# A change to a kernel

A Trainium2 kernel in Tile for eight cores. Each change is traced through the code before it is run; then its result is given, and at the end why.

## The inputs

From the reference program:

~~~python
kernel_name = 'mk_recurrent_d2_jaxref_r4_41cfc6'
~~~

The reference program's inputs, by name, type and shape, before any split over the cores:

~~~text
L0_attn_x: bfloat16 [4, 1024, 256]
L0_attn_qkv_w: bfloat16 [256, 768]
L0_attn_qkv_b: bfloat16 [768]
L0_attn_proj_w: bfloat16 [256, 256]
L0_attn_proj_b: bfloat16 [256]
L0_attn_rel_bias: bfloat16 [127, 16]
L0_ffn_w_router: bfloat16 [256, 32]
L0_ffn_w_gate: bfloat16 [32, 256, 256]
L0_ffn_w_up: bfloat16 [32, 256, 256]
L0_ffn_w_down: bfloat16 [32, 256, 256]
L1_attn_Wq: bfloat16 [256, 256]
L1_attn_bq: bfloat16 [256]
L1_attn_Wk: bfloat16 [256, 256]
L1_attn_bk: bfloat16 [256]
L1_attn_Wv: bfloat16 [256, 256]
L1_attn_bv: bfloat16 [256]
L1_ffn_Wg: bfloat16 [256, 8]
L1_ffn_bg: bfloat16 [8]
L1_ffn_W1: bfloat16 [8, 256, 1024]
L1_ffn_b1: bfloat16 [8, 1024]
L1_ffn_W2: bfloat16 [8, 1024, 256]
L1_ffn_b2: bfloat16 [8, 256]
~~~

## The kernel

This version passes the check below. Parts that the changes do not touch are left out, as marked.

~~~python
from contextlib import ExitStack
import numpy as np
import ml_dtypes
import concourse.bass as bass
import concourse.tile as tile
from concourse import mybir
F32 = mybir.dt.float32
BF = mybir.dt.bfloat16
U32 = mybir.dt.uint32
AF = mybir.ActivationFunctionType
OP = mybir.AluOpType
AX = mybir.AxisListType
GROUPS = [list(range(8))]
NB = 129
def input_shard_spec():
    ax = ("core_a", "core_b", "hbm")
    return {
        "L0_attn_x": (("core_a", "core_b"), "hbm", None),
        "L0_ffn_w_gate": (ax, None, None),
        "L0_ffn_w_up": (ax, None, None),
        "L0_ffn_w_down": (ax, None, None),
    }
def _consts():
    bf = ml_dtypes.bfloat16
    p = np.arange(128)
    ident = np.eye(128)
    ustrict = (p[:, None] < p[None, :]).astype(np.float64)
    uincl = (p[:, None] <= p[None, :]).astype(np.float64)
    nlow = -(p[:, None] >= p[None, :]).astype(np.float64)
    ones = np.ones((128, 128))
    seg = np.tile((np.arange(128) % 32 != 0)[None, :], (128, 1))
    iorow = np.repeat(np.arange(192)[None, :], 128, 0)
    ca = np.concatenate([ident, ones, iorow], 1).astype(bf)
    seg8 = np.tile((np.arange(64) % 8 != 0)[None, :], (128, 1))
    cb = np.concatenate([ustrict, uincl, nlow, seg, seg8], 1).astype(bf)
# ... lines 36 to 49 left out
    iota32 = np.tile(1.0 * ex, (128, 1))
    B1 = np.tile(1024.0 * e4 + 128 * core, (128, 1))
    B2 = np.tile(4096.0 + 32 * e4 - 128 - 1024 * e4, (128, 1))
    coef = np.tile(128.0 - 32 * np.arange(4), (128, 1))
    col = np.tile(np.arange(32.0), (128, 1))
    pp = p[:, None].astype(np.float64)
    mh = np.tile(np.array([-0.5] * 4 + [0.5, -1.0, 0, 0]), (128, 1))
# ... lines 57 to 59 left out
    cval = np.tile((np.arange(8) // 2)[None, :], (128, 1))
# ... lines 61 to 72 left out
    def __init__(self, tc, engine):
        self._tc, self._engine = tc, engine
    def __getattr__(self, name):
        fn = getattr(self._engine, name)
        return lambda *a, **k: self._tc.keep_in_program_order(fn(*a, **k))
def kernel(tc, ins, outs):
    nc = tc.nc
    V, S, G, PE = (_InOrder(tc, e) for e in (nc.vector, nc.scalar, nc.gpsimd, nc.tensor))
    SP = nc.sync
# ... lines 82 to 89 left out
    x2_d = nc.dram_tensor("x2_d", [4, 128, 256], BF)
    hsel_d = nc.inline_tensor(hsel_np, name="hsel")
    y_all = nc.dram_tensor("y_all", [5, 8, 128, 256], BF)
    x_all = nc.dram_tensor("x_all", [128, 8, 1024], BF)
    with (
        tc.sbuf_pool(name="sb", bufs=1) as sb,
        tc.sbuf_pool(name="wk", bufs=2) as wk,
        tc.psum_pool(name="pg", bufs=4) as pg,
        ExitStack() as l0ps,
    ):
        pb = l0ps.enter_context(tc.psum_pool(name="pb", bufs=2))
        def T(name, shape, dt=F32, tag=None):
            return sb.tile(shape, dt, name=name, tag=tag or name)
        def P1(shape=(128, 512), dt=F32):
            return pg.tile(list(shape), dt, name="pg1", tag="pg1")
        def P2(shape=(128, 1024), dt=F32):
            return pb.tile(list(shape), dt, name="pb1", tag="pb1")
        def AG(dst, src, pattern, stream, sizes=None):
            with tc.collective(replica_groups=GROUPS, shared_outs=[dst], sems=1, stream=stream) as cc:
                (recv,) = cc.sems
                inc = cc.remote_dma_broadcast_einops(dst, src, remote_sem=recv, repeat=pattern)
                cc.wait_inc(recv, inc, acquire=[dst])
# ... lines 112 to 130 left out
        rb = ins["L0_attn_rel_bias"][:, :]
        SP.dma_start(out=relT[:].rearrange("q j h -> q (j h)"), in_=bass.AP(rb.tensor, rb.offset, [[16, 64], [1, 1024]]))
        hsel = T("hsel", [16, 1024], BF)
        SP.dma_start(out=hsel[:], in_=hsel_d[:, :])
        def hold(inst, after, why):
            tc.add_manual_dep(
                inst.ins, after.ins.name, mybir.DependencyInfo(mybir.DependencyClass.Sync, mybir.DependencyReason.DATA), reason=why
            )
        wg = T("wg", [128, 4, 2, 256], BF)
# ... lines 140 to 151 left out
        b2r = T("b2r", [8, 256], BF)
        it512 = T("it512", [128, 512], mybir.dt.int16)
        W1 = T("W1", [128, 8, 2, 1024], BF)
        W2 = T("W2", [128, 8, 8, 256], BF)
        def load_l0(after, which):
            for t, n in which:
                if n in ("gate", "up", "down"):
                    i = SP.dma_start(out=t[:].rearrange("p e k f -> p (e k) f"), in_=ins["L0_ffn_w_" + n][:, :, :].rearrange("e (k p) f -> p (e k) f", p=128))
                elif n == "w":
                    i = SP.dma_start(out=t[:], in_=ins["L0_attn_proj_w"][:, :].rearrange("(k p) e -> p k e", p=128))
                else:
                    i = SP.dma_start(out=t[:], in_=ins["L0_attn_proj_b"][:].unsqueeze(0))
                hold(i, after, "behind the routing exchange")
        def load_one(chain, o, i):
            d = SP.dma_start(out=o, in_=i)
            hold(d, chain[-2], "two loads in flight")
            chain.append(d)
# ... lines 169 to 181 left out
        def load_w(after, es):
            chain = [after, after]
            ld = lambda o, i: load_one(chain, o, i)
            for e in es:
                ld(W1[:, e], ins["L1_ffn_W1"][e].rearrange("(k p) f -> p k f", p=128))
                ld(W2[:, e], ins["L1_ffn_W2"][e].rearrange("(t p) d -> p t d", p=128))
        ident, ones, iorow, io192 = ca[:, 0:128], ca[:, 128:256], ca[:, 256:384], ca[:, 256:448]
        ustr, uinc, nlow, seg = (cb[:, 128 * i : 128 * i + 128] for i in range(4))
        iota32, B1, B2 = cs[:, 0:32], cs[:, 32:64], cs[:, 64:96]
# ... lines 191 to 193 left out
        myexp, prior, carsel = pc[:, 0:4], pc[:, 4:12], pc[:, 12:20]
        mm, tp = PE.matmul, PE.transpose
        vB = T("vB", [128, 8, 8, 2, 17], BF)
        G.memset(vB[:], 0.0)
# ... lines 198 to 200 left out
        G.memset(exc[:, 0, :], 0.0)
        bias = T("bias", [64, 16, 64], BF)
        G.tensor_copy(out=bias[:], in_=relT[:, ::-1, :].rearrange("q j h -> q h j"))
        i2 = T("i2", [64, 2, 64], BF)
        for w in range(2):
            G.tensor_copy(out=i2[:, w, :], in_=ident[0:64, 0:64])
        def transpose_all(src, nm, tag=None):
            dst = T(nm, [128, 2, 512], BF, tag=tag)
            for k in range(2):
                pt = P1((128, 1024), BF)
                for c in range(4):
                    tp(out=pt[:, c * 128 : c * 128 + 128], in_=src[:, c, k * 128 : k * 128 + 128], identity=ident)
                (S.copy if k else V.tensor_copy)(out=dst[:, k, :], in_=pt[:, 0:512])
            return dst
# ... lines 215 to 219 left out
        def spin(n):
            jt = P1()
            for _ in range(n):
                mm(jt[:], junk[:, 0:128], junk[:], start=True, stop=True)
        spin(3)
        S.activation(out=warm[:], in_=one512[:, 0:1], func=AF.Sqrt)
        swp = P1()
        for k in range(2):
            mm(swp[:, 0:32], ones, wr[:, k, :], start=(k == 0), stop=(k == 1))
        ast = T("ast", [128, 4, 6])
        mv1 = T("mv1", [128, 4, 2])
# ... lines 231 to 237 left out
        V.tensor_copy(out=whl[:, :, 0, :], in_=wcn[:])
        V.tensor_tensor(out=whl[:, :, 1, :], in0=wcn[:], in1=whl[:, :, 0, :], op=OP.subtract)
        xT = T("xT", [128, 2, 512], BF)
        for k in range(2):
            pt = P1((128, 1024), BF)
            for c in range(4):
                tp(out=pt[:, c * 128 : c * 128 + 128], in_=x_sb[:, c, k * 128 : k * 128 + 128], identity=ident)
            (V.tensor_copy if k == 0 else S.copy)(out=xT[:, k, :], in_=pt[:, 0:512])
        iox = T("iox", [128, 128, 32], BF)
        def fill_iox(q):
            S.copy(out=iox[:, :, 8 * q : 8 * q + 8], in_=iorow.unsqueeze(2).to_broadcast([128, 128, 8]))
        fill_iox(0)
        for c in range(2, 4):
# ... lines 251 to 262 left out
        for c in range(4):
            V.max(out=mx8[:, c, :], in_=lg[:, c, :])
        for c in range(4):
            V.max_index(out=ix8[:, c, :], in_max=mx8[:, c, :], in_values=lg[:, c, :])
        pay = T("pay", [128, 4])
        V.tensor_copy(out=pay[:], in_=ix8[:, :, 0])
        ev = T("ev", [128, 8, 4])
        spin(3)
        with tc.collective(replica_groups=GROUPS, shared_outs=[ev[:]], sems=1, stream="idx") as cc:
            (recv,) = cc.sems
            inc = cc.remote_dma_broadcast_einops(ev[:], pay[:], remote_sem=recv, repeat="R p f -> S p R f")
            S.activation(out=rs1[:], in_=rs1[:], func=AF.Sqrt)
            fill_iox(1)
            fill_iox(2)
# ... lines 277 to 284 left out
            V.tensor_tensor(
                out=oh[:], in0=iota32.unsqueeze(1).to_broadcast(B432), in1=pay[:].unsqueeze(2).to_broadcast(B432), op=OP.is_equal
            )
            for c in range(4):
                G.tensor_tensor(out=exc[:, c + 1, :], in0=exc[:, c, :], in1=oh[:, c, :], op=OP.add)
            cc.wait_inc(recv, inc, acquire=[ev[:]])
        with tc.collective(replica_groups=GROUPS, shared_outs=[x_all[:, :, :]], sems=1, stream="xall") as cc:
# ... lines 292 to 294 left out
            pt = P1((128, 1024), BF)
            tp(out=pt[:, 0:6], in_=bq6[:], identity=ident[0:6, 0:6])
            V.tensor_scalar(bcol[:, 0:2], pt[:, 0:2], 0.25, None, OP.mult)
            V.tensor_copy(out=bcol[:, 2:6], in_=pt[:, 2:6])
# ... lines 299 to 305 left out
            def qk(m, o):
                pp_ = P1()
                cc_ = slice(o + m * 128, o + m * 128 + 128)
                for k in range(2):
                    mm(pp_[:], wqkv[:, k, cc_], xnT[:, k, :], start=(k == 0), stop=(k == 1))
                if o == 0:
                    S.activation(out=qT[:, m, :], in_=pp_[:], func=AF.Identity, scale=0.25, bias=bcol[:, m : m + 1])
                else:
                    S.activation(out=kT[:, m, :], in_=pp_[:], func=AF.Identity, bias=bcol[:, 2 + m : 3 + m])
            def kmask(engine, m, hs):
                ks = kT[:, m, :].rearrange("p (w k) -> p w k", w=8)
                for h in hs:
                    if engine is S:
                        S.activation(out=kM[:, m, :, h, :], in_=ks, func=AF.Copy, scale=hmask[:, h : h + 1])
                    else:
                        engine.tensor_scalar(kM[:, m, :, h, :], ks, hmask[:, h : h + 1], None, OP.mult)
# ... lines 322 to 324 left out
            MB = T("MB", [128, 2, 4, 32], BF)
            M = T("M", E3, BF)
            V.tensor_tensor(
                out=M[:], in0=evf.unsqueeze(1).to_broadcast(E3), in1=myexp.unsqueeze(2).to_broadcast(E3), op=OP.is_equal
            )
            Mf = M[:].rearrange("p e j -> p (e j)")
            sc = T("sc", [128, 128], BF)
            V.tensor_tensor_scan(out=sc[:], data0=seg, data1=Mf, initial=0.0, op0=OP.mult, op1=OP.add)
            posg = P1()
            mm(posg[:, 0:128], nlow, Mf, start=True, stop=False)
            mm(posg[:, 0:128], ones, sc[:], start=False, stop=True)
            pg3 = posg[:, 0:128].rearrange("p (e j) -> p e j", e=4)
            V.scalar_tensor_tensor(out=MB[:, 0], in0=pg3, scalar=160.0, in1=M[:], op0=OP.is_lt, op1=OP.mult)
            V.scalar_tensor_tensor(out=MB[:, 1], in0=pg3, scalar=128.0, in1=MB[:, 0], op0=OP.is_ge, op1=OP.mult)
            R2 = T("R2", E3)
            V.tensor_tensor(out=R2[:], in0=pg3, in1=MB[:, 0], op=OP.mult)
            R1 = T("R1", E3)
            V.tensor_tensor(out=R1[:], in0=MB[:, 1], in1=coef.unsqueeze(2).to_broadcast(E3), op=OP.mult)
            V.tensor_tensor(out=R2[:], in0=R2[:], in1=R1[:], op=OP.subtract)
            row = T("row", [128, 32], BF)
            with nc.allow_low_precision("rows below 128 are exact in bf16"):
                V.tensor_reduce(out=row[:], in_=R2[:].rearrange("p e j -> p j e"), axis=AX.X, op=OP.add)
            RH = T("RH", [128, 2, 2, 4, 32], BF)
            MB8 = MB[:].rearrange("p a e j -> p (a e) j")
            G.tensor_tensor(
                out=RH[:, 0].rearrange("p a e j -> p (a e) j"), in0=MB8, in1=colv.unsqueeze(1).to_broadcast([128, 8, 32]), op=OP.mult
            )
            G.tensor_scalar(RH[:, 1].rearrange("p a e j -> p (a e) j"), MB8, pv, None, OP.mult)
            OHs = T("OHs", [128, 128, 32], BF)
            for q in range(4):
                js = slice(8 * q, 8 * q + 8)
                V.tensor_tensor(
                    out=OHs[:, :, js], in0=iox[:, :, js], in1=row[:, js].unsqueeze(1).to_broadcast([128, 128, 8]), op=OP.is_equal
                )
            qk(0, 0)
            qk(1, 256)
            qk(1, 0)
            posp = P1()
            mm(posp[:, 0:160], ones, exc[:].rearrange("p c e -> p (c e)"), start=True, stop=False)
            mm(posp[:, 0:128], ustr, oh[:].rearrange("p c e -> p (c e)"), start=False, stop=True)
            pay2 = T("pay2", [128, 32])
            S.copy(out=pay2[:], in_=posp[:, 128:160])
# ... lines 367 to 386 left out
            ids = T("ids", [128, 1])
            V.tensor_reduce(out=ids[:], in_=idl[:, 4:8], axis=AX.X, op=OP.add)
            V.tensor_copy(out=idx[:, 4:5], in_=ids[:])
            V.tensor_tensor(out=idx[:, 0:4], in0=idl[:, 0:4], in1=idl[:, 4:8], op=OP.subtract)
            kmask(V, 1, (0, 1, 2, 3))
            kmask(G, 1, (4,))
            kmask(S, 1, (5, 6, 7))
            S.activation(out=warm[:], in_=one512[:, 0:1], func=AF.Exp)
            cc.wait_inc(recv, inc, acquire=[x_all[:, :, :]])
        xg = T("xg", [128, 5, 256], BF)
        xrows = x_all[:, :, :].rearrange("p r (c d) -> (p r c) d", c=4)
        gats = []
        for t in (4, 0, 1, 2, 3):
            gat = G.indirect_dma_start(
                out=xg[:, t, :], out_offset=None, in_=xrows, in_offset=bass.IndirectOffsetOnAxis(ap=idx[:, t : t + 1], axis=0)
            )
            gats.append(gat)
# ... lines 404 to 408 left out
        def v_proj(wq):
            pp_ = P1()
            for w in range(4):
                ww = 4 * wq + w
                for h2 in range(2):
                    o_ = pp_[64 * h2 : 64 * h2 + 64, w * 128 : w * 128 + 128]
                    for k in range(2):
                        mm(o_, xnT[:, k, 64 * ww : 64 * ww + 64], wv4[:, k, h2], start=(k == 0), stop=(k == 1))
            for h2 in range(2):
                ps = slice(64 * h2, 64 * h2 + 64)
                S.copy(out=vB[ps, 4 * wq : 4 * wq + 4, :, h2, 0:16], in_=pp_[ps, :].rearrange("p (w a d) -> p w a d", w=4, a=8))
# ... lines 420 to 423 left out
        at = {}
        def a_scores(pr):
            sp = P2()
            at[pr] = {"sp": sp}
            for m in range(2):
                sl = sp[:, 512 * m : 512 * m + 512]
                for w2 in range(2):
                    w = 2 * pr + w2
                    mm(
                        sl[64 * w2 : 64 * w2 + 64, :],
                        qT[:, m, 64 * w : 64 * w + 64],
                        kM[:, m, w].rearrange("p h k -> p (h k)"),
                        start=True,
                        stop=False,
                    )
                mm(sl, i2[:].rearrange("p a b -> p (a b)"), bias[:, 8 * m : 8 * m + 8, :].rearrange("p h k -> p (h k)"), start=False, stop=True)
            smx = wk.tile([128, 16], BF, name="smx", tag="smx")
            with nc.allow_low_precision("softmax is invariant to the shift; bf16 max"):
                V.tensor_reduce(out=smx[:], in_=sp[:].rearrange("p (h k) -> p h k", h=16), axis=AX.X, op=OP.max, negate=True)
            at[pr]["smx"] = smx
        def a_max(pr):
            sp, smx = at[pr]["sp"], at[pr]["smx"]
            ptm = P1((128, 1024), BF)
            tp(out=ptm[0:16, 0:128], in_=smx[:], identity=ident)
            mT = wk.tile([16, 128], BF, name="mT", tag="mT")
            V.tensor_copy(out=mT[:], in_=ptm[0:16, 0:128])
            at[pr]["mT"] = mT
        def a_exp(pr):
            sp, mT = at[pr]["sp"], at[pr]["mT"]
            for m in range(2):
                mm(sp[:, 512 * m : 512 * m + 512], mT[:], hsel[:, 512 * m : 512 * m + 512], start=False, stop=True, skip_group_check=True)
            pe_ = wk.tile([128, 1024], BF, name="pe_", tag="pe_")
            S.activation(out=pe_[:], in_=sp[:], func=AF.Exp)
            at[pr]["pe"] = pe_
        def a_tr(pr):
            pe_ = at[pr]["pe"]
            pt = P1((128, 1024), BF)
            for hp in range(8):
                tp(out=pt[:, hp * 128 : hp * 128 + 128], in_=pe_[:, hp * 128 : hp * 128 + 128], identity=ident)
            pT = wk.tile([128, 1024], BF, name="pT", tag="pT")
            V.tensor_copy(out=pT[:], in_=pt[:])
            at[pr]["pT"] = pT
        def a_av(pr):
            pT = at[pr]["pT"]
            op_ = P1()
            for w2 in range(2):
                w = 2 * pr + w2
                for hp in range(8):
                    mm(
                        op_[64 * w2 : 64 * w2 + 64, hp * 34 : hp * 34 + 34],
                        pT[:, hp * 128 + 64 * w2 : hp * 128 + 64 * w2 + 64],
                        vB[:, w, hp].rearrange("p a b -> p (a b)"),
                        start=True,
                        stop=True,
                    )
            o3 = op_[:, 0:272].rearrange("p (h d) -> p h d", h=16)
            rc = wk.tile([128, 16], F32, name="rc", tag="rc")
            V.reciprocal(out=rc[:], in_=o3[:, :, 16])
            V.tensor_tensor(
                out=aob[:, pr, :].rearrange("p (h d) -> p h d", h=16),
                in0=o3[:, :, 0:16],
                in1=rc[:].unsqueeze(2).to_broadcast([128, 16, 16]),
                op=OP.mult,
            )
        def a_aoT(pr):
            pt2 = P1((128, 1024), BF)
            for k in range(2):
                tp(out=pt2[:, k * 128 : k * 128 + 128], in_=aob[:, pr, k * 128 : k * 128 + 128], identity=ident)
            S.copy(out=aoT[:, :, pr * 128 : pr * 128 + 128], in_=pt2[:, 0:256].rearrange("p (k n) -> p k n", k=2))
        def a_out(pr):
            pp_ = P1()
            for k in range(2):
                mm(pp_[:, 0:256], aoT[:, k, pr * 128 : pr * 128 + 128], wp[:, k, :], start=(k == 0), stop=False)
            mm(pp_[:, 0:256], one512[:, 0:128], bpp[:], start=False, stop=True)
            S.mul(out=sO[:, pr, :], in_=pp_[:, 0:256], mul=0.5)
        WF = T("WF", [128, 3, 2, 258], BF)
        bF = T("bF", [1, 3, 258], BF)
        bhT = T("bhT", [128, 2, 3], BF)
        def wfreq(i):
            for m in range(2):
                pp_ = P1()
                for k in range(2):
                    mm(pp_[:, 0:258], whr[:, i, k, m * 128 : m * 128 + 128], fwd[:, k, :], start=(k == 0), stop=(k == 1))
                S.copy(out=WF[:, i, m, :], in_=pp_[:, 0:258])
            pp_ = P1()
            for k in range(2):
                mm(pp_[0:1, 0:258], bhT[:, k, i : i + 1], fwd[:, k, :], start=(k == 0), stop=(k == 1))
            S.copy(out=bF[:, i, :], in_=pp_[0:1, 0:258])
# ... lines 512 to 514 left out
        def x_tr(t):
            pt = P1((128, 1024), BF)
            for k in range(2):
                tp(out=pt[:, k * 128 : k * 128 + 128], in_=xg[:, t, k * 128 : k * 128 + 128], identity=ident)
            if t == 4:
                V.tensor_copy(out=xgT[:, :, :, 128:160], in_=pt[:, 0:256].rearrange("p (k e n) -> p k e n", k=2, e=4))
            else:
                V.tensor_copy(out=xgT[:, :, t, 0:128], in_=pt[:, 0:256].rearrange("p (k n) -> p k n", k=2))
        def f_up(e):
            for f in range(2):
                gu2 = P1()
                gp, up = gu2[:, 0:160], gu2[:, 160:320]
                for w, pp_ in ((wg, gp), (wu, up)):
                    for k in range(2):
                        mm(pp_, w[:, e, k, f * 128 : f * 128 + 128], xgT[:, k, e, :], start=(k == 0), stop=(k == 1))
                th = wk.tile([128, 160], F32, name="th", tag="th")
                S.activation(out=th[:], in_=gp, func=AF.Tanh, scale=0.5)
                gu = wk.tile([128, 160], F32, name="gu", tag="gu")
                V.scalar_tensor_tensor(out=gu[:], in0=th[:], scalar=1.0, in1=gp, op0=OP.add, op1=OP.mult)
                V.scalar_tensor_tensor(out=hx[:, e, f, :], in0=gu[:], scalar=0.5, in1=up, op0=OP.mult, op1=OP.mult)
        def f_down(e):
            yp = P1()
            for f in range(2):
                mm(yp[:, 0:256], hx[:, e, f, 0:128], wd[:, e, f, :], start=(f == 0), stop=(f == 1))
            S.copy(out=y_sb[:, e, :], in_=yp[:, 0:256])
        lpos = T("lpos", [128, 4])
        V.tensor_tensor(out=tmp[:], in0=oh[:], in1=lposp[:], op=OP.mult)
        V.tensor_reduce(out=lpos[:], in_=tmp[:], axis=AX.X, op=OP.add)
        b1s = T("b1s", [128, 4])
        b2s = T("b2s", [128, 4])
        for dst, Bx in ((b1s, B1), (b2s, B2)):
            V.tensor_tensor(out=tmp[:], in0=oh[:], in1=Bx.unsqueeze(1).to_broadcast(B432), op=OP.mult)
            V.tensor_reduce(out=dst[:], in_=tmp[:], axis=AX.X, op=OP.add)
        spin(4)
        a_scores(0)
# ... lines 550 to 563 left out
        lm = T("lm", B432)
        V.tensor_tensor(out=lm[:], in0=lg, in1=mx8[:, :, 0:1].to_broadcast(B432), op=OP.subtract)
        zs = T("zs", [128, 4])
        for c in range(4):
            S.activation(out=lm[:, c, :], in_=lm[:, c, :], func=AF.Exp, scale=rs1[:, c : c + 1], accum_out=zs[:, c : c + 1])
        gate = T("gate", [128, 4])
        f_up(2)
# ... lines 571 to 574 left out
        V.reciprocal(out=gate[:], in_=zs[:])
        pbm = T("pbm", [128, 32, 8])
        V.tensor_tensor(
            out=pbm[:], in0=ecnt[:].rearrange("p r e -> p e r"), in1=prior.unsqueeze(1).to_broadcast([128, 32, 8]), op=OP.mult
        )
        pbase = T("pbase", [128, 32])
        V.tensor_reduce(out=pbase[:], in_=pbm[:], axis=AX.X, op=OP.add)
        V.tensor_tensor(out=tmp[:], in0=oh[:], in1=pbase[:].unsqueeze(1).to_broadcast(B432), op=OP.mult)
        gpos = T("gpos", [128, 4])
        V.tensor_reduce(out=gpos[:], in_=tmp[:], axis=AX.X, op=OP.add)
        V.tensor_tensor(out=gpos[:], in0=gpos[:], in1=lpos[:], op=OP.add)
        ge = T("ge", [128, 4])
        V.scalar_tensor_tensor(out=ge[:], in0=gpos[:], scalar=160.0, in1=gate[:], op0=OP.is_lt, op1=OP.mult)
        V.tensor_scalar(gpos[:], gpos[:], 159.0, None, OP.min)
        hr = T("hr", [128, 4])
        V.scalar_tensor_tensor(out=hr[:], in0=gpos[:], scalar=128.0, in1=b2s[:], op0=OP.is_ge, op1=OP.mult)
        V.tensor_tensor(out=b1s[:], in0=gpos[:], in1=b1s[:], op=OP.add)
        hidx = T("hidx", [128, 4], U32)
        V.tensor_tensor(out=hidx[:], in0=hr[:], in1=b1s[:], op=OP.add)
# ... lines 594 to 596 left out
        f_down(3)
        yo = P1()
        for e in range(4):
            for f in range(2):
                mm(yo[32 * e : 32 * e + 32, 0:256], hx[:, e, f, 128:160], wd[:, e, f, :], start=(f == 0), stop=(f == 1))
        ylast = S.copy(out=y_sb[:, 4, :], in_=yo[:, 0:256])
        ydst = [y_all[t, :, :, :] for t in range(5)]
        with tc.collective(replica_groups=GROUPS, shared_outs=ydst, sems=1, stream="y") as cc:
            (recv,) = cc.sems
            inc = 0
# ... lines 607 to 625 left out
            for k in range(2):
                tp(out=pt[:, 4 * k : 4 * k + 3], in_=bhr[:, k * 128 : k * 128 + 128], identity=ident[0:3, 0:3])
            S.copy(out=bhT[:], in_=pt[:, 0:8].rearrange("p (k n) -> p k n", k=2)[:, :, 0:3])
            b1T = T("b1T", [128, 64])
            pt = P1((128, 1024), BF)
            tp(out=pt[:, 0:64], in_=b1r[:], identity=ident[0:64, 0:64])
            S.copy(out=b1T[:], in_=pt[:, 0:64])
            a_tr(3)
            a_av(2)
# ... lines 635 to 642 left out
        for c in range(4):
            ygat = G.indirect_dma_start(
                out=yt[:, c, :], out_offset=None, in_=yrows, in_offset=bass.IndirectOffsetOnAxis(ap=hidx[:, c : c + 1], axis=0)
            )
        load_w(ygat, range(1, 8))
        x2 = T("x2", [128, 4, 256], tag="wg")
        xn2 = T("xn2", [128, 4, 256], BF, tag="qT")
        x2T = T("x2T", [128, 2, 512], BF, tag="kT")
        bst = T("bst", [128, 4, 6])
        mv2 = T("mv2", [128, 4, 2])
        rs2 = T("rs2", [128, 4])
        def x2_a(c):
            r = wk.tile([128, 256], F32, name="r", tag="r")
            V.scalar_tensor_tensor(out=r[:], in0=yt[:, c, :], scalar=ge[:, c : c + 1], in1=xn[:, c, :], op0=OP.mult, op1=OP.add)
            th2 = wk.tile([128, 256], F32, name="th2", tag="th2")
            S.activation(out=th2[:], in_=r[:], func=AF.Tanh, scale=0.5)
            rr[c] = (r, th2)
        def x2_b(cs):
# ... lines 661 to 674 left out
        def x2_c(c):
            cc_ = slice(c, c + 1)
            V.tensor_scalar(xn2[:, c, :], x2[:, c, :], mv2[:, cc_, 0], rs2[:, cc_], OP.subtract, OP.mult)
            pt = P1((128, 1024), BF)
            for k in range(2):
                tp(out=pt[:, k * 128 : k * 128 + 128], in_=xn2[:, c, k * 128 : k * 128 + 128], identity=ident)
            S.copy(out=x2T[:, :, c * 128 : c * 128 + 128], in_=pt[:, 0:256].rearrange("p (k n) -> p k n", k=2))
        rr = {}
        x2_a(0)
# ... lines 684 to 699 left out
        for c in range(4):
            for k in range(2):
                mm(gl[:, c, :], x2T[:, k, c * 128 : c * 128 + 128], wg1[:, k, :], start=(k == 0), stop=False)
            mm(gl[:, c, :], one512[:, 0:128], bg1[:], start=False, stop=True)
        l0ps.close()
        pa = l0ps.enter_context(tc.psum_pool(name="pa", bufs=1))
        B48 = [128, 4, 8]
        l1 = T("l1", B48)
        V.tensor_copy(out=l1[:], in_=gl)
        m8 = T("m8", B48)
        i8 = T("i8", B48, U32)
        for c in range(4):
            V.max(out=m8[:, c, :], in_=l1[:, c, :])
        for c in range(4):
            V.max_index(out=i8[:, c, :], in_max=m8[:, c, :], in_values=l1[:, c, :])
        pe1 = T("pe1", B48)
        V.tensor_tensor(out=pe1[:], in0=m8[:], in1=m8[:, :, 0:1].to_broadcast(B48), op=OP.subtract)
        S.activation(out=pe1[:], in_=pe1[:], func=AF.Exp)
        z1 = T("z1", [128, 4])
        V.tensor_reduce(out=z1[:], in_=pe1[:], axis=AX.X, op=OP.add)
        if2 = T("if2", [128, 4, 2])
        V.tensor_copy(out=if2[:], in_=i8[:, :, 0:2])
        den = T("den", [128, 4])
        V.tensor_scalar(den[:], pe1[:, :, 1], 1.0, None, OP.add)
        V.scalar_tensor_tensor(out=den[:], in0=z1[:], scalar=1e-8, in1=den[:], op0=OP.mult, op1=OP.add)
        V.reciprocal(out=den[:], in_=den[:])
        w12 = T("w12", [128, 4, 2])
        V.tensor_tensor(out=w12[:], in0=pe1[:, :, 0:2], in1=den[:].unsqueeze(2).to_broadcast([128, 4, 2]), op=OP.mult)
        E8 = [128, 8, 8]
        ifj = if2[:].rearrange("p c k -> p (c k)")
        M2 = T("M2", E8, BF)
        V.tensor_tensor(
            out=M2[:], in0=ifj.unsqueeze(1).to_broadcast(E8), in1=iota32[:, 0:8].unsqueeze(2).to_broadcast(E8), op=OP.is_equal
        )
        M2f = M2[:].rearrange("p e j -> p (e j)")
        sc2 = T("sc2", [128, 64], BF)
        V.tensor_tensor_scan(out=sc2[:], data0=seg8, data1=M2f, initial=0.0, op0=OP.mult, op1=OP.add)
        wj = w12[:].rearrange("p c k -> p (c k)")
        wh = T("wh", [128, 8], BF)
        wl = T("wl", [128, 8])
        V.tensor_copy(out=wh[:], in_=wj)
        V.tensor_tensor(out=wl[:], in0=wj, in1=wh[:], op=OP.subtract)
        RH2 = T("RH2", [128, 4, 8, 8], BF)
        V.tensor_tensor(out=RH2[:, 0], in0=M2[:], in1=cval.unsqueeze(1).to_broadcast(E8), op=OP.mult)
        G.tensor_scalar(RH2[:, 1], M2[:], p1v, None, OP.mult)
        V.tensor_tensor(out=RH2[:, 2], in0=M2[:], in1=wh[:].unsqueeze(1).to_broadcast(E8), op=OP.mult)
        V.tensor_tensor(out=RH2[:, 3], in0=M2[:], in1=wl[:].unsqueeze(1).to_broadcast(E8), op=OP.mult)
        f = T("f", [128, 4, 3, 2, NB], BF, tag="vB")
        hr_ = T("hr_", [128, 4, 5, NB], tag="kM")
        mag, raw = hr_[:, :, 0:3, :], hr_[:, :, 3:5, :]
        xk = T("xk", [128, 4, 2, NB], BF, tag="aob")
        s1 = T("s1", [128, 4, 256], BF, tag="wd")
        def cmul(dst, a, b, conj):
            ta = wk.tile([128, 2, NB], F32, name="ta", tag="th")
            tb = wk.tile([128, 2, NB], F32, name="tb", tag="gu")
            V.tensor_tensor(out=ta[:], in0=a, in1=b, op=OP.mult)
            V.tensor_tensor(out=tb[:, 0, :], in0=a[:, 0, :], in1=b[:, 1, :], op=OP.mult)
            V.tensor_tensor(out=tb[:, 1, :], in0=a[:, 1, :], in1=b[:, 0, :], op=OP.mult)
            V.tensor_tensor(out=dst[:, 0, :], in0=ta[:, 0, :], in1=ta[:, 1, :], op=OP.add if conj else OP.subtract)
            V.tensor_tensor(out=dst[:, 1, :], in0=tb[:, 1, :], in1=tb[:, 0, :], op=OP.subtract if conj else OP.add)
        xk2 = lambda c: xk[:, c].rearrange("p a n -> p (a n)")
        def freq(c, i):
            pp_ = P1()
            for k in range(2):
                mm(pp_[:, 0:258], x2T[:, k, c * 128 : c * 128 + 128], WF[:, i, k, :], start=(k == 0), stop=False)
            mm(pp_[:, 0:258], one512[:, 0:128], bF[:, i, :], start=False, stop=True)
            S.copy(out=f[:, c, i].rearrange("p a n -> p (a n)"), in_=pp_[:, 0:258])
        def power(c):
            sq = wk.tile([128, 3, 2, NB], F32, name="sq", tag="pe_")
            V.tensor_tensor(out=sq[:], in0=f[:, c], in1=f[:, c], op=OP.mult)
            V.tensor_tensor(out=mag[:, c], in0=sq[:, :, 0, :], in1=sq[:, :, 1, :], op=OP.add)
            cmul(raw[:, c], f[:, c, 1], f[:, c, 2], False)
        def units():
            mflat = mag[:].rearrange("p c b n -> p c (b n)")
            S.activation(out=mflat, in_=mflat, func=AF.Sqrt)
            V.tensor_scalar(mflat, mflat, 1e-8, None, OP.add)
            V.tensor_tensor(out=mag[:, :, 1, :], in0=mag[:, :, 1, :], in1=mag[:, :, 2, :], op=OP.mult)
            V.reciprocal(out=mag[:, :, 1, :], in_=mag[:, :, 1, :])
            for c in range(4):
                V.tensor_tensor(out=xk[:, c], in0=raw[:, c], in1=mag[:, c, 1, :].unsqueeze(1).to_broadcast([128, 2, NB]), op=OP.mult)
        def units_q():
            for c in range(4):
                V.reciprocal(out=mag[:, c, 0, :], in_=mag[:, c, 0, :])
        tall = T("tall", [128, 8, 2])
        cd = T("cd", [128, 2, 2, 128], BF)
        def carry():
            totp = P1()
            for b in range(2):
                for c in range(4):
                    mm(totp[:, b : b + 1], xk2(c)[:, 128 * b : 128 * b + 128], ones[:, 0:1], start=(c == 0), stop=(c == 3))
            tot = T("tot", [128, 2])
            V.tensor_copy(out=tot[:], in_=totp[:, 0:2])
            AG(tall[:], tot[:], "R p f -> S p R f", "car")
            cm = T("cm", [128, 8, 2])
            G.tensor_tensor(out=cm[:], in0=tall[:], in1=carsel.unsqueeze(2).to_broadcast([128, 8, 2]), op=OP.mult)
            car = T("car", [128, 2])
            V.tensor_reduce(out=car[:], in_=cm[:].rearrange("p r b -> p b r"), axis=AX.X, op=OP.add)
            carh = T("carh", [128, 2], BF)
            carl = T("carl", [128, 2])
            V.tensor_copy(out=carh[:], in_=car[:])
            carf = T("carf", [128, 2])
            V.tensor_copy(out=carf[:], in_=carh[:])
            V.tensor_tensor(out=carl[:], in0=car[:], in1=carf[:], op=OP.subtract)
            for b in range(2):
                G.tensor_scalar(cd[:, b, 0, :], ident, carf[:, b : b + 1], None, OP.mult)
                G.tensor_scalar(cd[:, b, 1, :], ident, carl[:, b : b + 1], None, OP.mult)
        ob = {}
        def unbind_a(c):
            cp = P1()
            mm(cp[:, 0:258], uinc, xk2(c), start=True, stop=False)
            for c2 in range(c):
                mm(cp[:, 0:258], ones, xk2(c2), start=False, stop=False)
            for b in range(2):
                for a in range(2):
                    mm(cp[:, 128 * b : 128 * b + 128], ones, cd[:, b, a, :], start=False, stop=(a == 1 and b == 1))
            o_ = wk.tile([128, 2, NB], BF, name="o_", tag="o_")
            oc = wk.tile([128, 2, NB], F32, name="oc", tag="r")
            cmul(oc[:], cp[:, 0:258].rearrange("p (a n) -> p a n", a=2), f[:, c, 0], True)
            V.tensor_tensor(out=o_[:], in0=oc[:], in1=mag[:, c, 0, :].unsqueeze(1).to_broadcast([128, 2, NB]), op=OP.mult)
            ob[c] = o_
        def unbind_b(c):
            of = ob[c][:].rearrange("p a n -> p (a n)")
            pt2 = P1((128, 1024), BF)
            for k in range(2):
                tp(out=pt2[:, k * 128 : k * 128 + 128], in_=of[:, k * 128 : k * 128 + 128], identity=ident)
            oT = wk.tile([128, 2, 128], BF, name="oT", tag="oT")
            V.tensor_copy(out=oT[:], in_=pt2[:, 0:256].rearrange("p (k n) -> p k n", k=2))
            ob[c] = oT
        def unbind_c(c):
            oT = ob[c]
            pp_ = P1()
            for k in range(2):
                mm(pp_[:, 0:256], oT[:, k, :], inv[:, k, :], start=(k == 0), stop=(k == 1))
            V.tensor_scalar(s1[:, c, :], pp_[:, 0:256], 0.5, None, OP.mult)
        freq(0, 0)
        freq(0, 1)
        freq(0, 2)
        posq = P1()
        mm(posq[:, 0:64], nlow, M2f, start=True, stop=False)
        mm(posq[:, 0:64], ones, sc2[:], start=False, stop=True)
        pm = T("pm", E8)
        V.scalar_tensor_tensor(
            out=pm[:], in0=posq[:, 0:64].rearrange("p (e j) -> p e j", e=8), scalar=255.0, in1=M2[:], op0=OP.min, op1=OP.mult
        )
        row2 = T("row2", [128, 8])
        V.tensor_reduce(out=row2[:], in_=pm[:].rearrange("p e j -> p j e"), axis=AX.X, op=OP.add)
        OH2 = T("OH2", [128, 8, 192], BF, tag="OHs")
        for j in range(8):
            V.tensor_scalar(OH2[:, j, :], io192, row2[:, j : j + 1], None, OP.is_equal)
        freq(1, 0)
        freq(1, 1)
        slp = P1()
        RJ = lambda j: RH2[:].rearrange("p q e j -> p (q e) j")[:, :, j]
        for j in range(8):
            mm(slp[:, 0:32], OH2[:, j, 0:128], RJ(j), start=(j == 0), stop=(j == 7))
        for h in range(2):
            for j in range(8):
                mm(slp[64 * h : 64 * h + 64, 32:64], OH2[:, j, 128:192], RJ(j), start=(j == 0), stop=(j == 7))
        sl = T("sl", [128, 2, 4, 8])
        V.tensor_copy(out=sl[:].rearrange("p a q e -> p (a q e)"), in_=slp[:, 0:64])
        tv = T("tv", [128, 12])
        ws = T("ws", [128, 12])
        V.scalar_tensor_tensor(out=tv[:, 0:8], in0=sl[:, 0, 0], scalar=128.0, in1=sl[:, 0, 1], op0=OP.mult, op1=OP.add)
        for h in range(2):
            ps = slice(64 * h, 64 * h + 64)
            ev_ = lambda q: sl[ps, 1, q].rearrange("p (b t) -> p b t", t=2)[:, :, h]
            V.scalar_tensor_tensor(out=tv[ps, 8:12], in0=ev_(0), scalar=128.0, in1=ev_(1), op0=OP.mult, op1=OP.add)
        ix2 = T("ix2", [128, 12], U32)
        V.tensor_scalar(ix2[:], tv[:], -1.0, 0.0, OP.add, OP.max)
        xg2 = T("xg2", [128, 12, 256], BF, tag="iox")
        order = []
        for b in range(4):
            order += [2 * b, 8 + b, 2 * b + 1]
        x2rows = x2_d[:, :, :].rearrange("c p d -> (c p) d")
        for t in order:
            gi = G.indirect_dma_start(
                out=xg2[:, t, :], out_offset=None, in_=x2rows, in_offset=bass.IndirectOffsetOnAxis(ap=ix2[:, t : t + 1], axis=0)
            )
            for x_ in xrow:
                hold(gi, x_, "rows written")
        V.tensor_tensor(out=ws[:, 0:8], in0=sl[:, 0, 2], in1=sl[:, 0, 3], op=OP.add)
        for h in range(2):
            ps = slice(64 * h, 64 * h + 64)
            ev_ = lambda q: sl[ps, 1, q].rearrange("p (b t) -> p b t", t=2)[:, :, h]
            V.tensor_tensor(out=ws[ps, 8:12], in0=ev_(2), in1=ev_(3), op=OP.add)
        PTt = [T("PT0", [128, 4, 512], BF, tag="wu")] + [T("PT%d" % i, [128, 2, 512], BF, tag=g) for i, g in enumerate(("xg", "xgT", "hx", "y_sb"), 1)]
        PT = [PTt[0][:, i] for i in range(4)] + [PTt[1 + i // 2][:, i % 2] for i in range(8)]
        PT = {t: PT[n] for n, t in enumerate(order)}
        def place(t):
            V.tensor_scalar(PT[t], it512[:], tv[:, t : t + 1], None, OP.is_equal)
        freq(1, 2)
        for i in range(3):
            freq(2, i)
        cw = T("cw", B48)
        ok = [T("ok0", B48), T("ok1", B48)]
        for k in range(2):
            V.tensor_tensor(
                out=ok[k][:],
                in0=iota32[:, 0:8].unsqueeze(1).to_broadcast(B48),
                in1=if2[:, :, k : k + 1].to_broadcast(B48),
                op=OP.is_equal,
            )
            V.tensor_tensor(out=ok[k][:], in0=ok[k][:], in1=w12[:, :, k : k + 1].to_broadcast(B48), op=OP.mult)
        V.tensor_tensor(out=cw[:], in0=ok[0][:], in1=ok[1][:], op=OP.add)
        cwb = T("cwb", B48, BF)
        V.tensor_copy(out=cwb[:], in_=cw[:])
        cwT = T("cwT", [8, 512], BF)
        pt = P1((128, 1024), BF)
        for c in range(4):
            tp(out=pt[0:8, c * 128 : c * 128 + 128], in_=cwb[:, c, :], identity=ident)
        S.copy(out=cwT[:], in_=pt[0:8, 0:512])
        acc = pa.tile([128, 1024], F32, name="acc", tag="acc")
        for b in range(2):
            mm(acc[:, 512 * b : 512 * b + 512], junk[:, 0:128], junk[:], start=True, stop=False)
        ac = lambda c: acc[:, 256 * c : 256 * c + 256]
        for c in range(4):
            mm(ac(c), cwT[:, c * 128 : c * 128 + 128], b2r[:], start=False, stop=False)
        x2g = T("x2g", [128, 2, 8, 192], BF, tag="OHs")
        hTs, yb = {}, {}
        def g_tr(t):
            pt = P1((128, 1024), BF)
            for k in range(2):
                tp(out=pt[:, k * 128 : k * 128 + 128], in_=xg2[:, t, k * 128 : k * 128 + 128], identity=ident)
            if t < 8:
                V.tensor_copy(out=x2g[:, :, t, 0:128], in_=pt[:, 0:256].rearrange("p (k n) -> p k n", k=2))
            else:
                e = 2 * (t - 8)
                V.tensor_copy(out=x2g[:, :, e : e + 2, 128:192], in_=pt[:, 0:256].rearrange("p (k e n) -> p k e n", k=2, e=2))
        def up(e):
            hTs[e] = T("hT", [128, 8, 192], BF, tag=("wqkv", "whr")[e % 2])
            for q in range(4):
                pp_ = P1()
                for f2 in range(2):
                    ft = 2 * q + f2
                    for k in range(2):
                        mm(pp_[:, 192 * f2 : 192 * f2 + 192], W1[:, e, k, ft * 128 : ft * 128 + 128], x2g[:, k, e, :], start=(k == 0), stop=(k == 1))
                for f2 in range(2):
                    ft = 2 * q + f2
                    S.activation(out=hTs[e][:, ft, :], in_=pp_[:, 192 * f2 : 192 * f2 + 192], func=AF.Gelu_apprx_tanh, bias=b1T[:, e * 8 + ft : e * 8 + ft + 1])
        def evac(t, yp):
            y_ = wk.tile([128, 256], BF, name="y2", tag="y2")
            S.activation(out=y_[:], in_=yp, func=AF.Copy, scale=ws[:, t : t + 1])
            yb[t] = y_
        def down(e):
            yA = py.tile([128, 256], F32, name="yA", tag="yA")
            for ft in range(8):
                mm(yA[:], hTs[e][:, ft, 0:128], W2[:, e, ft, :], start=(ft == 0), stop=(ft == 7))
            evac(e, yA[:])
            if e % 2 == 0:
                yb["B"] = py.tile([128, 256], F32, name="yB", tag="yB")
            h = e % 2
            for ft in range(8):
                mm(yb["B"][64 * h : 64 * h + 64, :], hTs[e][:, ft, 128:192], W2[:, e, ft, :], start=(ft == 0), stop=(ft == 7))
            if h:
                evac(8 + e // 2, yb["B"][:])
        def combine(t, last=False):
            for c in range(4):
                mm(ac(c), PT[t][:, c * 128 : c * 128 + 128], yb[t][:], start=False, stop=False)
        py = l0ps.enter_context(tc.psum_pool(name="py", bufs=1))
        power(0)
        for t in order[0:3]:
            g_tr(t)
        power(1)
        for e in range(8):
            up(e)
            if e == 0:
                for i in range(3):
                    freq(3, i)
                for t in order[3:5]:
                    g_tr(t)
                for t in order[0:3]:
                    place(t)
                power(2)
            elif 2 * e + 1 < 8 or e < 7:
                nxt = e + 2
                if nxt < 8:
                    for t in ((nxt, 8 + nxt // 2) if nxt % 2 == 0 else (nxt,)):
                        g_tr(t)
                if e + 1 < 8:
                    for t in ((e + 1, 8 + (e + 1) // 2) if (e + 1) % 2 == 0 else (e + 1,)):
                        if t not in order[0:3]:
                            place(t)
            if e == 1:
                power(3)
            if e == 2:
                units()
            if e > 0:
                down(e - 1)
            if e > 1:
                combine(e - 2)
                if e % 2 and e > 2:
                    combine(8 + (e - 3) // 2)
            if e == 3:
                carry()
                units_q()
            if e == 4:
                unbind_a(0)
            if e == 5:
                unbind_a(1)
                unbind_b(0)
            if e == 6:
                unbind_a(2)
                unbind_b(1)
                unbind_c(0)
                unbind_a(3)
            if e == 7:
                unbind_b(2)
                unbind_c(1)
        unbind_b(3)
        unbind_c(2)
        down(7)
        combine(6)
        unbind_c(3)
        combine(7)
        combine(11)
        for b in range(2):
            mm(acc[:, 512 * b : 512 * b + 512], junk[:, 0:128], junk[:], start=False, stop=True)
        fin = T("fin", [128, 4, 256], BF, tag="xT")
        for c in range(4):
            th3 = wk.tile([128, 256], F32, name="th2", tag="th2")
            S.activation(out=th3[:], in_=ac(c), func=AF.Tanh, scale=0.5)
            r = wk.tile([128, 256], F32, name="r3", tag="r")
            V.scalar_tensor_tensor(out=r[:], in0=th3[:], scalar=1.0, in1=ac(c), op0=OP.add, op1=OP.mult)
            V.tensor_tensor(out=r[:], in0=r[:], in1=s1[:, c, :], op=OP.mult)
            V.tensor_tensor(out=fin[:, c, :], in0=r[:], in1=x2[:, c, :], op=OP.add)
        oall = T("oall", [128, 4, 8, 256], BF, tag="kM")
        o4 = out[:, :, :].rearrange("b s d -> (b s) d").rearrange("(r c p) d -> c p r d", r=8, p=128)
        odst = [oall[:, c] for c in range(4)]
        with tc.collective(replica_groups=GROUPS, shared_outs=odst, sems=4, stream="out") as cc:
            incs = []
            for c in range(4):
                incs.append(cc.remote_dma_broadcast_einops(odst[c], fin[:, c, :], remote_sem=cc.sems[c], repeat="R p f -> S p R f"))
            for c in range(4):
                cc.wait_inc(cc.sems[c], incs[c], acquire=[odst[c]])
        for c in range(4):
            SP.dma_start(out=o4[c], in_=oall[:, c])
~~~

## The check

Each version is built for the chip and then run in the instruction-level simulator with its race detector on. The run must end, and the outputs must be finite and agree with the reference within bounds. A version can fail by a data race, a semaphore race, a deadlock, NaN or inf, wrong values, a read of memory that it has not written, or a refusal by the build. The simulator fills memory that was never written with NaN and refuses most reads of bytes that still belong to an earlier tile. Tile gives a tile its slot at its first write; tiles of one tag take their slots in the order in which the code first writes them, while other ready work may be reordered; a deadlock over slots is found when the kernel is built.

## Change 1, to the kernel above

~~~diff
--- before.py
+++ after.py
@@ -843,6 +843,8 @@
         )
         row2 = T("row2", [128, 8])
         V.tensor_reduce(out=row2[:], in_=pm[:].rearrange("p e j -> p j e"), axis=AX.X, op=OP.add)
+        lost = T("lost", [128, 8])
+        V.tensor_scalar(lost[:], row2[:], 192.0, None, OP.is_ge)
         OH2 = T("OH2", [128, 8, 192], BF, tag="OHs")
         for j in range(8):
             V.tensor_scalar(OH2[:, j, :], io192, row2[:, j : j + 1], None, OP.is_equal)
@@ -901,6 +903,17 @@
             )
             V.tensor_tensor(out=ok[k][:], in0=ok[k][:], in1=w12[:, :, k : k + 1].to_broadcast(B48), op=OP.mult)
         V.tensor_tensor(out=cw[:], in0=ok[0][:], in1=ok[1][:], op=OP.add)
+        lostk = lost[:].rearrange("p (c k) -> p c k", c=4)
+        cwo = T("cwo", B48)
+        for k in range(2):
+            V.tensor_tensor(out=ok[k][:], in0=ok[k][:], in1=lostk[:, :, k : k + 1].to_broadcast(B48), op=OP.mult)
+        V.tensor_tensor(out=cwo[:], in0=ok[0][:], in1=ok[1][:], op=OP.add)
+        lsum = T("lsum", [128, 1], BF)
+        V.tensor_reduce(out=lsum[:], in_=lost[:], axis=AX.X, op=OP.max)
+        nlp = P1()
+        mm(nlp[0:1, 0:1], lsum[:], ones[:, 0:1], start=True, stop=True)
+        nlost = T("nlost", [1, 1], mybir.dt.int32)
+        V.tensor_copy(out=nlost[:], in_=nlp[0:1, 0:1])
         cwb = T("cwb", B48, BF)
         V.tensor_copy(out=cwb[:], in_=cw[:])
         cwT = T("cwT", [8, 512], BF)
@@ -955,6 +968,28 @@
         def combine(t, last=False):
             for c in range(4):
                 mm(ac(c), PT[t][:, c * 128 : c * 128 + 128], yb[t][:], start=False, stop=False)
+        def overflow():
+            ET = mybir.EngineType
+            n = nc.values_load(nlost[0:1, 0:1], engines=(ET.PE, ET.DVE, ET.Activation), min_val=0, max_val=128)
+            with tc.If(n > 0):
+                for e in range(8):
+                    for c in range(4):
+                        hy = T("hO", [128, 10, 128], BF, tag="iox")
+                        hO, y_ = hy[:, 0:8], hy[:, 8:10].rearrange("p a n -> p (a n)")
+                        for q in range(2):
+                            pp_ = P1()
+                            for f4 in range(4):
+                                for k in range(2):
+                                    ft = 4 * q + f4
+                                    nc.tensor.matmul(pp_[:, 128 * f4 : 128 * f4 + 128], W1[:, e, k, ft * 128 : ft * 128 + 128], x2T[:, k, c * 128 : c * 128 + 128], start=(k == 0), stop=(k == 1))
+                            for f4 in range(4):
+                                ft = 4 * q + f4
+                                nc.scalar.activation(out=hO[:, ft, :], in_=pp_[:, 128 * f4 : 128 * f4 + 128], func=AF.Gelu_apprx_tanh, bias=b1T[:, e * 8 + ft : e * 8 + ft + 1])
+                        yo = P1()
+                        for ft in range(8):
+                            nc.tensor.matmul(yo[:, 0:256], hO[:, ft, :], W2[:, e, ft, :], start=(ft == 0), stop=(ft == 7))
+                        nc.vector.tensor_scalar(y_, yo[:, 0:256], cwo[:, c, e : e + 1], None, OP.mult)
+                        nc.tensor.matmul(ac(c), ident, y_, start=False, stop=False)
         py = l0ps.enter_context(tc.psum_pool(name="py", bufs=1))
         power(0)
         for t in order[0:3]:
@@ -1005,6 +1040,7 @@
             if e == 7:
                 unbind_b(2)
                 unbind_c(1)
+                overflow()
         unbind_b(3)
         unbind_c(2)
         down(7)
~~~

### Trace

1. The diff, hunk by hunk.
   - Hunk 1: new `lost` [128, 8] fp32, written by `V.tensor_scalar` from `row2` with `is_ge` 192.
   - Hunk 2: `ok[0]` and `ok[1]` are multiplied in place by `lostk`, and their sum goes to `cwo` [128, 4, 8]. `lsum` [128, 1] bf16 is a reduce by max. One `P1` tile `nlp` holds a 1×1 matmul, and `nlost` is a [1, 1] int32 copy of it.
   - Hunk 3: `overflow()` loads `nlost` on PE, DVE and Activation. Under `tc.If(n > 0)` it runs 8 × 4 trips over tag `iox`, tag `pg1`, `W1`, `W2`, `x2T`, `b1T`, `cwo` and `acc`.
   - Hunk 4: `overflow()` is called at the end of the trip e = 7.

2. `lost`. `row2` is the reduced `pm`, that is `min(posq, 255) * M2` summed over e. Each column j has one chosen expert, so one term survives. In `posq`, the `ones` product counts all entries in columns up to j, and `nlow` takes off those of column j at partitions p' and above. The result is a zero-based rank. `OH2` compares with `io192`, whose values are 0 to 191, so rank 191 keeps its slot and rank 192 does not. `is_ge` 192 marks exactly the dropped entries; the cap at 255 stays above 192.

3. Column order of `lost`. `ifj` is `if2` flattened as `p (c k)`, so j = 2c + k. `lostk` splits `p (c k)` with c = 4: j = 0 is c 0, k 0; j = 5 is c 2, k 1; j = 7 is c 3, k 1. It matches `ok[k]`, indexed [p, c, e].

4. Does overwriting `ok` damage `cw`? `V.tensor_tensor(out=cw[:], ...)` precedes the new loop on the same in-order wrapper, and Tile tracks the read before the overwrite. `cw` keeps its full weights, so `cwT` and `b2r` still add the second bias for dropped entries too. Adding `b2r` again in `overflow` would count it twice; the new code does not add it.

5. `lsum`: `V.tensor_reduce(out=lsum[:], in_=lost[:], axis=AX.X, op=OP.max)` has a bf16 output and no `nc.allow_low_precision`. Would the build refuse it? Both printed reductions with bf16 outputs, `row` (add) and `smx` (max), sit inside that context. Max rounds one value and accumulates nothing, and here the value is 0 or 1, exact in bf16. The bf16 `tensor_tensor_scan` into `sc` is unwrapped. Whether the check covers max is not decided by any printed line, and the Trainium skill does not say. It stays as a risk, not a finding.

6. The count. `lsum` is a [128, 1] stationary operand and `ones[:, 0:1]` the moving one, both bf16, so the output is [1, 1] fp32 in PSUM with `start=True`. Only `nlp[0:1, 0:1]` is read, and that byte range was just written. Its value runs from 0 to 128, which agrees with `max_val=128`. DVE may read PSUM, and `nlost` is in SBUF, where it is written whole before the load.

7. PSUM banks. After `l0ps.close()`, `pg` holds four slots of one bank, `acc` two banks, and `yA` and `yB` one each: 4 + 2 + 2 = 8. `overflow` adds no tag. Its `pp_` uses 4 × 128 = 512 fp32 columns, one full bank, and `yo` uses 256.

8. Flags inside `pp_`. At f4 = 1, k = 0, `start=True` clears the bits of the whole bank while f4 = 0 is already complete with k = 1 issued. By the Trainium skill's PSUM page, only bits are cleared, not data, so the finished columns survive. The four `activation` calls then read 128 written columns each.

9. Tag `iox`, bufs 1. `iox` is 128 × 32 × 2 = 8192 bytes per partition, `xg2` 6144, `hy` 10 × 128 × 2 = 2560, so the slot is large enough. Is `xg2` still needed at e = 7? `g_tr` runs for `order[0:3]` = 0, 8, 1, at e = 0 for 2 and 9, then 3 at e = 1, 4 and 10 at e = 2, 5 at e = 3, 6 and 11 at e = 4, and 7 at e = 5. All twelve are consumed before the call.

10. Rotation of `hy` inside the block. Trip (0, 0): ACT writes `hO` rows 0 to 7, PE reads them into `yo`, DVE writes rows 8 to 9 as `y_`, and PE adds `y_` into `ac(0)`. Trip (0, 1) first writes a new `hy` only once that last matmul frees the slot. Nothing in a trip needs the next tile before finishing the old one. A middle trip, (4, 2), and the last, (7, 3), have the same chain. Each trip takes three `pg1` tiles, each read within the trip.

11. Could the conditional unit wait for a `pg1` slot held across it? Before the call, `unbind_a(3)`, `unbind_b(2)` and `unbind_c(1)` all evacuate their PSUM tiles, and `up(7)` has its activations. `unbind_b(3)` and the later `P1` tiles come after in code order, and first writes within a tag follow that order. No printed `pg1` tile spans the block, so no cycle appears.

12. The instructions inside use `nc.tensor`, `nc.scalar` and `nc.vector`, not the in-order wrappers. Does `ac(c)` then race with `combine`? Tile records the accesses to `acc` and orders the unit against them. If the branch is not taken, `acc` is left as it was. All three engines used inside appear in the `engines` tuple; Pool and SP have no instruction in the block.

13. Values and lifetimes when taken. `x2T` (tag `kT`), `W1`, `W2` and `b1T` have no later printed tile on their tags; `load_w(ygat, range(1, 8))` covers experts 1 to 7, and expert 0 is read by `up(0)` either way. `hO` as [f, token] against `W2` gives [token, 256]; `cwo[:, c, e : e + 1]` scales per token, and `ident` adds the rows to the same `ac(c)` that `combine` fills. `y_` is contiguous, 2 × 128 = 256 elements. The terms fall only on entries that had no slot.

14. Closing of `acc`: the final `junk` matmuls with `stop=True` come after the call, so the group is still open during `overflow`. New SBUF tiles are small: `lost` 32 bytes, `cwo` 128, and two of a few bytes.

15. Weighing. No certain fault was found. The remaining doubts are the unwrapped bf16 max of step 5 and how the conditional is built with values on three engines. The riskiest new access is the write of `hO` over the slot of `xg2`, closed by the last `g_tr(7)` at e = 5. The forecast is a pass, with a build refusal as the main alternative.

Verdict before the run: it passes the check (chance of passing: 64 in 100).

### Result

The version passed the check.

## Why change 1 passed

A near version deadlocked:

~~~text
concourse.bass_interp.DeadlockException: Deadlock detected!
Tile y2_1980 (needed by I-1943, BassTileConditionalBlock from kernel.py::974) is waiting for a slot of tag 'y2' (without tag= or offset=, a tile's tag is its name) of pool 'wk' (bufs=2); only 1 of that tag's slots is held (by y2_1903), but this control-flow block can't start until as many are free as its body uses.
If the tiles on a line above must be live at the same time, raise bufs= for their tag or give some of them another tag.
Core 0, ins I-3193, InstMatmult from kernel.py::77 deadlocked waiting for instruction I-1943, BassTileConditionalBlock from kernel.py::974 to start in instruction I-3193
[cut]
~~~

From that version to this one:

~~~diff
--- before.py
+++ after.py
@@ -975,5 +975,6 @@
                 for e in range(8):
                     for c in range(4):
-                        hO = T("hO", [128, 8, 128], BF, tag="iox")
+                        hy = T("hO", [128, 10, 128], BF, tag="iox")
+                        hO, y_ = hy[:, 0:8], hy[:, 8:10].rearrange("p a n -> p (a n)")
                         for q in range(2):
                             pp_ = P1()
@@ -981,14 +982,13 @@
                                 for k in range(2):
                                     ft = 4 * q + f4
-                                    mm(pp_[:, 128 * f4 : 128 * f4 + 128], W1[:, e, k, ft * 128 : ft * 128 + 128], x2T[:, k, c * 128 : c * 128 + 128], start=(k == 0), stop=(k == 1))
+                                    nc.tensor.matmul(pp_[:, 128 * f4 : 128 * f4 + 128], W1[:, e, k, ft * 128 : ft * 128 + 128], x2T[:, k, c * 128 : c * 128 + 128], start=(k == 0), stop=(k == 1))
                             for f4 in range(4):
                                 ft = 4 * q + f4
-                                S.activation(out=hO[:, ft, :], in_=pp_[:, 128 * f4 : 128 * f4 + 128], func=AF.Gelu_apprx_tanh, bias=b1T[:, e * 8 + ft : e * 8 + ft + 1])
+                                nc.scalar.activation(out=hO[:, ft, :], in_=pp_[:, 128 * f4 : 128 * f4 + 128], func=AF.Gelu_apprx_tanh, bias=b1T[:, e * 8 + ft : e * 8 + ft + 1])
                         yo = P1()
                         for ft in range(8):
-                            mm(yo[:, 0:256], hO[:, ft, :], W2[:, e, ft, :], start=(ft == 0), stop=(ft == 7))
-                        y_ = wk.tile([128, 256], BF, name="y2", tag="y2")
-                        V.tensor_scalar(y_[:], yo[:, 0:256], cwo[:, c, e : e + 1], None, OP.mult)
-                        mm(ac(c), ident, y_[:], start=False, stop=False)
+                            nc.tensor.matmul(yo[:, 0:256], hO[:, ft, :], W2[:, e, ft, :], start=(ft == 0), stop=(ft == 7))
+                        nc.vector.tensor_scalar(y_, yo[:, 0:256], cwo[:, c, e : e + 1], None, OP.mult)
+                        nc.tensor.matmul(ac(c), ident, y_, start=False, stop=False)
         py = l0ps.enter_context(tc.psum_pool(name="py", bufs=1))
         power(0)
~~~

The easiest break is slots across `with tc.If(n > 0):`. The message supplies the rule: "this control-flow block can't start until as many are free as its body uses".

At `overflow()`, in trip e = 7, `down(6)` has already run `evac(6, ...)`. Its `y2` tile is read only by `combine(6)`, written after the loop. `combine(5)` and `combine(10)` stand earlier, so one `y2` tile is still live. That matches "only 1 of that tag's slots is held (by y2_1903)"; y2_1903 is likely `yb[6]`.

The near version took `wk.tile([128, 256], BF, name="y2", tag="y2")` inside the block, so both slots had to be free. The waiting matmul I-3193 comes from line 77, the `lambda` of the in-order wrapper; the message does not say which call it belongs to. `combine(6)`, whose reads would free the slot, is written after the block on the same in-order engine and adds to the same `acc`, so it stays behind the block.

Here `hy[:, 8:10].rearrange("p a n -> p (a n)")` puts the result in the `iox` tile, so the body uses no `wk` tag. `iox` is free: its last holder, `xg2`, is last read by `g_tr(7)` at e = 5. All four `pg1` slots can also come free, since every earlier `P1` tile has its reads before the block.

The near diff also replaces the in-order wrappers by plain engines. That part alone was not run; the message names the slot.

On a chip. No chip run of this version is shown, and a pass in the simulator leaves that open.

The trace in hindsight. The forecast was right. Steps 9 and 11 decided it: they ask which `iox` and `pg1` tiles are live when the block starts, and both counts hold (twelve `g_tr` calls finished by e = 5; no `pg1` tile spans the call). The trace did not state that a block needs all its body's slots free at its start, and it did not notice that `y_` avoids tag `y2`, of which one slot is held there.

The result settles the doubt of step 5, the unwrapped bf16 max, and that of step 15, the build of the conditional on three engines. Both rested on builder behaviour that the printed lines do not show. Whether the check's inputs make `n` positive is not shown.

To carry over. When a conditional block is added in Tile, count for each tag that its body allocates the tiles still live at that point and read only after the block; the block needs its body's slots free before it can start.
